# Relational graph attention over edges, then a top-two mixture of experts

A Trainium2 kernel in raw Bass, and a series of changes to it. Each change is traced through the code, then its result is given.

The kernel runs in phases: tables are built, nodes are projected, edge tiles are attended to, the node update is normalised and routed, experts run on scattered rows, and the results are combined. In `edges` each of the 978 steps pairs one tile of 128 edges with one window of 32 nodes, and a running minimum `nm` and the sums in `acc` carry the softmax across steps. Each phase gives each engine that it uses its own instruction stream, most of them driven by `walk`, which unrolls the ends of a range and loops over the middle. Buffers rotate by slot, and counting semaphores order producers against consumers, with DMA completions counted in sixteens. `Scope` closes a phase by clearing its semaphores and passing an all-engine barrier.

## The inputs

The reference program's inputs, by name, type and shape:

~~~text
x: float32 [6250, 256]
src: int32 [100000]
dst: int32 [100000]
edge_type_64: int32 [100000]
L0_gnn_query_emb: float32 [256]
L0_gnn_Wq: float32 [256, 256]
L0_gnn_bq: float32 [256]
L0_gnn_Wk: float32 [256, 256]
L0_gnn_bk: float32 [256]
L0_gnn_Wv: float32 [256, 256]
L0_gnn_bv: float32 [256]
L0_gnn_rel_w: float32 [64, 64]
L0_gnn_Wo: float32 [256, 256]
L0_gnn_bo: float32 [256]
L0_gnn_gamma: float32 [256]
L0_gnn_beta: float32 [256]
L0_ffn_Wr: float32 [256, 8]
L0_ffn_br: float32 [8]
L0_ffn_ln_g: float32 [8, 256]
L0_ffn_ln_b: float32 [8, 256]
L0_ffn_W1: float32 [8, 256, 1024]
L0_ffn_b1: float32 [8, 1024]
L0_ffn_W2: float32 [8, 1024, 256]
L0_ffn_b2: float32 [8, 256]
~~~

## The kernel

This version passes the check below. Parts that the changes do not touch are left out, as marked.

~~~python
import numpy as np
import concourse.bass as bass
from concourse import mybir
from contextlib import ExitStack
F32 = mybir.dt.float32
BF16 = mybir.dt.bfloat16
I32 = mybir.dt.int32
I16 = mybir.dt.int16
U32 = mybir.dt.uint32
ALU = mybir.AluOpType
ACT = mybir.ActivationFunctionType
AX = mybir.AxisListType
P = 128
N_NODES, N_EDGES = 6250, 100000
D = 256
HEADS, HD = 4, 64
N_REL = 64
NT = -(-N_NODES // P)
NPAD = NT * P
WIN = 32
NWIN = NPAD // WIN
WPT = P // WIN
ET = -(-N_EDGES // P) + 1
ET_PAD = -(-ET // P) * P
STEPS = ET + NWIN - 1
STEPS_PAD = -(-STEPS // P) * P
PAD_DST = NPAD - 1
VW = HD + 1
ROW = D + HEADS * VW
QREC = 2 * P
FAR = 1.0e30
FLOOR = 1.0e20
SCALE = 1.0 / HD ** 0.5
SPC = STEPS_PAD // P
EPS = 1e-5
E, H = 8, 1024
KD, KH = D // P, H // P
MT = (2 * NPAD + E * (P - 1)) // P
def wait(eng, sem, value):
    if not (isinstance(value, int) and value <= 0):
        eng.wait_ge(sem, value)
class Step:
    def __init__(self, turn, at, period=4):
        self.period = period
        self.turn = turn + at // period
        self.slot = at % period
        self.n = turn * period + at
        self.par = self.slot % 2
        self.base, self.at = turn, at
    @property
    def quad(self):
        return 2 * self.turn + self.slot // 4
    @property
    def half(self):
        return 2 * self.turn + self.slot // 2
    def __add__(self, k):
        return Step(self.base, self.at + k, self.period)
    def __sub__(self, k):
        return self + (-k)
def walk(eng, first, last, body, period=4, head=1, tail=0):
    start = head
    lead = start * period + first
    turns = (last + 1 - tail - lead) // period
    if turns < 2:
        for n in range(first, last + 1):
            body(Step(0, n, period))
        return
    for n in range(first, lead):
        body(Step(0, n, period))
    with eng.Fori(start, start + turns) as turn:
        for k in range(period):
            body(Step(turn, first + k, period))
    for n in range(lead + turns * period, last + 1):
        body(Step(0, n, period))
def four_values(nc, row, largest):
    return nc.values_load_multi_w_load_instructions(row, engines=[mybir.EngineType.SP], min_val=0, max_val=largest)[1]
class Scope:
    def __init__(self, nc, tag):
        self.nc, self.tag, self.stack, self.sems = nc, tag, ExitStack(), []
    def __enter__(self):
        self.stack.__enter__()
        return self
    def __exit__(self, *a):
        self.nc.clear_and_free_semaphores(self.sems)
        self.nc.all_engine_barrier()
        return self.stack.__exit__(*a)
    def sb(self, name, shape, dt=F32):
        return self.stack.enter_context(self.nc.sbuf_tensor(f"{self.tag}_{name}", shape, dt))
    def ps(self, name, shape):
        bank = self.stack.enter_context(self.nc.psum_tensor(f"{self.tag}_{name}", [P, 512], F32))
        if len(shape) == 2:
            return bank[:, 0:shape[1]]
        return bank[:, 0:shape[1] * shape[2]].rearrange("p (a b) -> p a b", a=shape[1])
    def sem(self, name):
        self.sems.append(self.nc.alloc_semaphore(f"{self.tag}_{name}"))
        return self.sems[-1]
    def block(self):
        return self.nc.Block()
def rows(ap, first, count):
    return ap[bass.ds(first, count), :]
def setup(nc, a, g, s):
    sb, ps, sem = s.sb, s.ps, s.sem
# ... lines 103 to 138 left out
    LOADS = 19
    CH = 15
    with s.block() as block:
        @block.sync
        def _(sp):
# ... lines 144 to 165 left out
            load(g.b2f[:], a["b2"])
            sp.wait_ge(made, 2)
            sp.dma_start(a["wtab"].rearrange("(p c) -> p c", p=P), wi[:]).then_inc(tables_out, 16)
            sp.wait_ge(tables_out, 16)
            sp.dma_start(wrow[:], spread(a["wtab"][0:STEPS])).then_inc(tables_in, 16)
            sp.dma_start(g.wreg[0:1, :], a["wtab"].rearrange("(o n) -> o n", o=1)).then_inc(tables_in, 16)
            sp.wait_ge(last_ok, 1)
            sp.dma_start(a["lasttab"].rearrange("(p c) -> p c", p=P), lasti[:]).then_inc(last_out, 16)
            sp.wait_ge(last_out, 16)
            sp.dma_start(g.lastreg[0:1, :], a["lasttab"][0:NWIN].rearrange("(o n) -> o n", o=1)).then_inc(tables_in, 16)
            sp.wait_ge(r16_ok, 1)
            sp.dma_start(a["dts"].rearrange("(p c) k -> p (c k)", p=P), rec16[:].rearrange("p c k -> p (c k)")).then_inc(dt_out, 16)
            sp.wait_ge(dt_out, 16)
            sp.wait_ge(tables_in, 48)
        @block.gpsimd
        def _(pool):
            made_of = [0]
            def link(ins):
                made_of[0] += 1
                ins.then_inc(g.gp, 1)
                pool.wait_ge(g.gp, made_of[0])
            imprecise = dict(allow_small_or_imprecise_dtypes=True)
            link(pool.iota(sno[:], pattern=[[1, SPC]], base=0, channel_multiplier=SPC, **imprecise))
            link(pool.iota(keyj[:], pattern=[[1, ET - 1]], base=1, channel_multiplier=0, **imprecise))
            link(pool.iota(wno[:], pattern=[[1, 2]], base=0, channel_multiplier=2, **imprecise))
            link(pool.iota(pno[:], pattern=[[0, 1]], base=0, channel_multiplier=1))
            link(pool.iota(g.tileno[:], pattern=[[1, MT]], base=0, channel_multiplier=0, **imprecise))
            link(pool.iota(g.iota8[:], pattern=[[1, E]], base=0, channel_multiplier=0, **imprecise))
            link(pool.memset(g.ident[:], 0.0))
            link(pool.memset(g.tri[:], 1.0))
            link(pool.affine_select(out=g.ident[:], in_=g.ident[:], compare_op=ALU.not_equal, fill=1.0, base=0,
                                    pattern=[[-1, P]], channel_multiplier=1))
            link(pool.affine_select(out=g.tri[:], in_=g.tri[:], compare_op=ALU.is_gt, fill=0.0, base=0,
                                    pattern=[[1, P]], channel_multiplier=-1))
            pool.wait_ge(made, 1)
            for c in range(SPC):
                pool.indirect_dma_start(out=rec[:, c, :], out_offset=None, in_=a["edges"],
                                        in_offset=bass.IndirectOffsetOnAxis(ap=ji[:, c:c + 1], axis=0)).then_inc(recs_in, 16)
        @block.vector
        def _(v):
            v.memset(relt2[:], 0.0).then_inc(zeroed, 1)
            v.memset(zero[:], 0.0).then_inc(zeroed, 1)
            v.memset(g.ones[:], 1.0).then_inc(zeroed, 1)
            v.memset(g.eps[:], EPS).then_inc(zeroed, 1)
            done = [0]
            def link(ins):
                done[0] += 1
                ins.then_inc(chain, 1)
                v.wait_ge(chain, done[0])
            v.wait_ge(first_in, 16)
            v.wait_ge(g.gp, 10)
            link(v.tensor_single_scalar(firstw[:], first[:], 5, ALU.arith_shift_right))
            link(v.tensor_tensor(key[:], firstw[:], keyj[:], ALU.add))
            for c in range(SPC):
                link(v.tensor_scalar(hit[:, 0:ET - 1], key[:], sno[:, c:c + 1], 0.0, ALU.is_le, ALU.add, accum_out=jf[:, c:c + 1]))
            v.tensor_copy(ji[:], jf[:]).then_inc(made, 1)
            link(v.tensor_tensor(wi[:], sno[:], jf[:], ALU.subtract))
            v.tensor_scalar(wi[:], wi[:], float(NWIN - 1), None, ALU.min).then_inc(made, 1)
            link(v.tensor_single_scalar(noi[:], pno[:], WIN - 1, ALU.bitwise_and))
            link(v.tensor_single_scalar(rmi[:], pno[:], N_REL - 1, ALU.bitwise_and))
            link(v.tensor_copy(nof[:], noi[:]))
            link(v.tensor_copy(g.rmod[:], rmi[:]))
            v.wait_ge(loaded, 16 * LOADS)
            v.wait_ge(zeroed, 4)
            v.tensor_scalar(relt2[:], relt2[:], 0.2, None, ALU.mult).then_inc(zeroed, 1)
            for c in range(KD):
                v.tensor_scalar(qwide[:, c, :], g.ones[:], qcol[:, c:c + 1], 0.1, ALU.mult, ALU.mult).then_inc(zeroed, 1)
            v.wait_ge(pe_done, 1)
            link(v.tensor_copy(g.wqr[:].rearrange("p k (c n) -> p k c n", c=2),
                               pw[:].rearrange("p (k c) n -> p k c n", c=2)))
            v.wait_ge(pe_done, 2)
            link(v.tensor_tensor(cq[:], pc[:, 0:4], bqc[:], ALU.add))
            v.tensor_scalar(g.ncq[:], cq[:, 0:2], -SCALE, None, ALU.mult).then_inc(made, 1)
            link(v.tensor_tensor(g.ckv[:], pr[:], bkv[:], ALU.add))
            v.wait_ge(pe_done, 3)
            link(v.tensor_scalar(g.ncqr[:], pc[:, 4:6], -SCALE, None, ALU.mult))
            v.wait_ge(tables_in, 32)
            link(v.tensor_scalar(g.nabs[:], wrow[:], float(WIN), nof[:, 0:1], ALU.mult, ALU.add))
            link(v.tensor_copy(wf[:], wrow[:]))
            link(v.tensor_tensor(hit[:, 1:STEPS], wf[:, 1:STEPS], wf[:, 0:STEPS - 1], ALU.not_equal))
            link(v.tensor_scalar(g.fresh[:, 1:STEPS], hit[:, 1:STEPS], FAR, None, ALU.mult))
            link(v.memset(g.fresh[:, 0:1], FAR))
            for c in range(2):
# ... lines 249 to 257 left out
        def _(pe):
            pe.wait_ge(zeroed, 7)
            for k in range(KD):
                for c in range(2):
                    last = nc.tensor.matmul(pw[:, 2 * k + c, :], wqt[:, c, k * P:(k + 1) * P], relt2[:], start=True, stop=True)
            last.then_inc(pe_done, 1)
            for c in range(4):
                for k in range(KD):
                    w = g.wq if c < 2 else wqp
                    last = nc.tensor.matmul(pc[:, c:c + 1], w[:, k, (c % 2) * P:(c % 2 + 1) * P], qwide[:, k, 0:1],
                                            start=(k == 0), stop=(k == KD - 1))
            for k in range(KD):
                last = nc.tensor.matmul(pr[:], qwide[:, k, :], g.wkv[:, k, :], start=(k == 0), stop=(k == KD - 1))
            last.then_inc(pe_done, 1)
            pe.wait_ge(made, 3)
            for c in range(2):
                last = nc.tensor.matmul(pc[:, 4 + c:5 + c], relt2[:], cq[:, 2 + c:3 + c], start=True, stop=True)
            last.then_inc(pe_done, 1)
            pe.wait_ge(src_ok, 1)
            for c in range(SPC):
                last = nc.tensor.transpose(pidx[c // 4][:, c % 4, :], srcf[:, c, :], g.ident[:])
                if c % 4 == 3:
                    last.then_inc(pidx_ok, 1)
        @block.scalar
        def _(act):
            act.wait_ge(zeroed, 2)
            xs = a["xs"].rearrange("(t p) d -> p t d", p=P)
            for t in range(0, MT, CH):
                n = min(CH, MT - t)
                act.dma_start(xs[:, t:t + n, :], zero[:, None, :].to_broadcast([P, n, D])).then_inc(g.xs_clear, 16)
            act.wait_ge(g.xs_clear, 16 * (-(-MT // CH)))
def nodes(nc, a, g, s):
# ... lines 290 to 310 left out
    with s.block() as block:
        @block.sync
        def _(sp):
            def load(t):
                wait(sp, x1_ok, t.n - 1)
                sp.dma_start(xin[t.slot][:], rows(a["x"], t.n * P, P)).then_inc(x_in[t.slot], 16)
            def store(t):
                sp.wait_ge(kv_ok, t.n + 1)
                sp.dma_start(rows(a["kvtab"], t.n * P, P), kv[t.slot][:]).then_inc(kv_out[t.slot], 16)
                sp.wait_ge(qo_ok, t.n + 1)
                sp.dma_start(a["qtab"][bass.ds(t.n * WPT, WPT), :, :].rearrange("w p n -> p w n"), qo[t.slot][:]).then_inc(qo_out[t.slot], 16)
            load(Step(0, 0, 2))
            load(Step(0, 1, 2))
            def both(t):
                load(t + 2)
                store(t)
            walk(sp, 0, NT - 3, both, period=2)
            store(Step(0, NT - 2, 2))
            store(Step(0, NT - 1, 2))
            for i in range(2):
                n = (NT + 1 - i) // 2
                sp.wait_ge(kv_out[i], 16 * n)
                sp.wait_ge(qo_out[i], 16 * n)
        @block.vector
        def _(v):
# ... lines 336 to 339 left out
            def norm(t):
# ... lines 341 to 351 left out
                v.tensor_scalar(x1s[b][:], xin[b][:], mv[b][:, 0:1], rs[b][:, 0:1],
                                ALU.subtract, ALU.mult).then_inc(x1_ok, 1)
            def keep(t):
                b = t.slot
# ... lines 356 to 369 left out
        def _(pool):
            def keep(t):
                pool.wait_ge(x1_ok, t.n + 1)
                pool.sem_inc(x1_seen, 1)
                pool.tensor_tensor(g.x1[:, bass.ds(t.n * D, D)], x1s[t.slot][:], g.bo[:], ALU.add).then_inc(x1_kept, 1)
            walk(pool, 0, NT - 1, keep, period=2)
        @block.scalar
        def _(act):
# ... lines 378 to 401 left out
            xT_of(Step(0, 0, 2))
            def body(t):
                sd_of(t + 1)
                xT_of(t + 1)
                q_of(t)
# ... lines 407 to 409 left out
        def _(pe):
# ... lines 411 to 431 left out
            def both(t):
                turn_x(t + 1)
                products(t)
            walk(pe, 0, NT - 2, both, period=2)
            products(Step(0, NT - 1, 2))
def edges(nc, a, g, s):
    sb, ps, sem = s.sb, s.ps, s.sem
    two, four, eight = range(2), range(4), range(8)
    ix = [sb(f"ix{i}", [P, 4], I32) for i in two]
    dt = [sb(f"dt{i}", [P, 4, 2, P], I16) for i in two]
    q = [sb(f"q{i}", [P, QREC]) for i in eight]
    kv = [sb(f"kv{i}", [P, ROW]) for i in eight]
# ... lines 444 to 449 left out
    old = [sb(f"old{i}", [P, 1]) for i in two]
    cor = [sb(f"cor{i}", [P, 1]) for i in four]
    pr = [sb(f"pr{i}", [P, P]) for i in two]
    prT = [sb(f"prT{i}", [P, P]) for i in two]
    acc = sb("acc", [P, 8, VW])
    pk = [ps(f"pk{i}", [P, KD, P]) for i in two]
    psc = [ps(f"psc{i}", [P, P]) for i in two]
    ppT = [ps(f"ppT{i}", [P, P]) for i in two]
    pav = [ps(f"pav{i}", [P, VW]) for i in two]
    dt_in = [sem(f"dt_in{i}") for i in two]
    acc_out = [sem(f"acc_out{i}") for i in two]
    q_in = [sem(f"q_in{i}") for i in eight]
    kv_in = [sem(f"kv_in{i}") for i in eight]
    ix_ok, pool_seen, pk_ok, kT_ok, rel_ok, far_ok, sc_ok = (sem(x) for x in (
        "ix_ok", "pool_seen", "pk_ok", "kT_ok", "rel_ok", "far_ok", "sc_ok"))
    msk_ok, nm_ok, old_ok, pr_ok, ppT_ok, prT_ok, av_ok, acc_ok, cor_ok, dve_seen = (sem(x) for x in (
        "msk_ok", "nm_ok", "old_ok", "pr_ok", "ppT_ok", "prT_ok", "av_ok", "acc_ok", "cor_ok", "dve_seen"))
    LAST = STEPS - 1
    with s.block() as block:
        @block.sync
        def _(sp):
            def load_q(t, w):
                wait(sp, sc_ok, t.n - 7)
                sp.dma_start(q[t.slot][:], a["qtab"][bass.ds(w, 1), :, :].rearrange("o p k -> p (o k)")).then_inc(q_in[t.slot], 16)
            windows = []
            def body(t):
                if t.slot % 4 == 0:
                    windows[:] = four_values(nc, g.wreg[0:1, bass.ds(t.n, 4)], NWIN - 1)
                load_q(t, windows[t.slot % 4])
            walk(sp, 0, LAST, body, period=8)
        @block.gpsimd
        def _(pool):
            def gather(t):
                b, half = t.slot, t.slot // 4
                if t.slot % 4 == 0:
                    wait(pool, kv_in[b + 3], t.turn * 16)
                    if not (isinstance(t.n, int) and t.n < 8):
                        pool.sem_inc(pool_seen, 1)
                    pool.tensor_copy(ix[half][:], g.idx[:, bass.ds(t.n, 4)]).then_inc(ix_ok, 1)
                    pool.wait_ge(ix_ok, t.quad + 1)
                    pool.sem_inc(pool_seen, 1)
                wait(pool, av_ok, t.n - 7)
                if not (isinstance(t.n, int) and t.n < 8):
                    pool.sem_inc(pool_seen, 1)
                pool.indirect_dma_start(out=kv[b][:], out_offset=None, in_=a["kvtab"],
                                        in_offset=bass.IndirectOffsetOnAxis(ap=ix[half][:, b % 4:b % 4 + 1], axis=0)).then_inc(kv_in[b], 16)
            walk(pool, 0, LAST, gather, period=8)
        @block.vector
        def _(v):
            v.memset(acc[:, 7, :], 0.0).then_inc(acc_ok, 1)
            v.memset(nm[1][:], 0.0).then_inc(nm_ok, 1)
            def masks(t):
                b, p = t.slot // 4, t.par
                if t.slot % 4 == 0:
                    v.wait_ge(dt_in[b], t.turn * 16 + 16)
                wait(v, sc_ok, t.n - 1)
                v.tensor_scalar(rel[p][:], dt[b][:, t.slot % 4, 1, :], g.rmod[:, 0:1], None, ALU.is_equal).then_inc(rel_ok, 1)
                v.tensor_scalar(far[p][:], dt[b][:, t.slot % 4, 0, :], g.nabs[:, bass.ds(t.n, 1)], FAR, ALU.not_equal, ALU.mult).then_inc(far_ok, 1)
            def maxima(t):
                p = t.par
                wait(v, cor_ok, t.n - 1)
                v.wait_ge(nm_ok, t.n + 1)
                v.tensor_scalar(old[p][:], nm[1 - p][:], g.fresh[:, bass.ds(t.n, 1)], None, ALU.add).then_inc(old_ok, 1)
                v.wait_ge(sc_ok, t.n + 1)
                v.wait_ge(far_ok, t.n + 1)
                v.sem_inc(dve_seen, 1)
                v.tensor_tensor_reduce(out=msk[p][:], in0=psc[p][:], in1=far[p][:], scale=1.0, scalar=FLOOR,
                                       op0=ALU.add, op1=ALU.min, accum_out=mx[p][:]).then_inc(msk_ok, 1)
                v.wait_ge(msk_ok, t.n + 1)
                v.tensor_tensor(nm[p][:], mx[p][:], old[p][:], ALU.min).then_inc(nm_ok, 1)
            def add(t):
                p = t.par
                if t.slot % 4 == 0:
                    wait(v, acc_out[t.slot // 4], t.turn * 16)
                v.wait_ge(av_ok, t.n + 1)
                v.wait_ge(acc_ok, t.n + 1)
                v.scalar_tensor_tensor(out=acc[:, t.slot, :], in0=acc[:, (t.slot - 1) % 8, :], scalar=cor[t.slot % 4][:, 0:1],
                                       in1=pav[p][:], op0=ALU.mult, op1=ALU.add).then_inc(acc_ok, 1)
            at = lambda n: Step(0, n, 8)
            masks(at(0))
            masks(at(1))
            maxima(at(0))
            masks(at(2))
            maxima(at(1))
            def body(t):
                masks(t + 1)
                maxima(t)
                add(t - 2)
            walk(v, 2, LAST - 1, body, period=8)
            maxima(at(LAST))
            for n in range(LAST - 2, LAST + 1):
                add(at(n))
        @block.scalar
        def _(act):
            def k_of(t):
                act.wait_ge(pk_ok, t.n + 1)
                wait(act, sc_ok, t.n - 1)
                act.activation(kT[t.par][:], pk[t.par][:], ACT.Copy).then_inc(kT_ok, 1)
            def weights(t):
                p = t.par
                act.wait_ge(nm_ok, t.n + 2)
                wait(act, ppT_ok, t.n - 1)
                act.activation(pr[p][:], msk[p][:], ACT.Exp, bias=nm[p][:, 0:1], scale=-1.0).then_inc(pr_ok, 1)
                wait(act, acc_ok, t.n - 2)
                act.activation(cor[t.slot % 4][:], old[p][:], ACT.Exp, bias=nm[p][:, 0:1], scale=-1.0).then_inc(cor_ok, 1)
            def w_of(t):
                act.wait_ge(ppT_ok, t.n + 1)
                wait(act, av_ok, t.n - 1)
                act.activation(prT[t.par][:], ppT[t.par][:], ACT.Copy).then_inc(prT_ok, 1)
            def load_dt(t):
                b = t.slot // 4
                wait(act, far_ok, t.n - 4)
                act.dma_start(dt[b][:].rearrange("p s k e -> p (s k e)"),
                             a["dts"][bass.ds(t.n, 4), :].rearrange("(o s) k -> o (s k)", o=1).to_broadcast([P, 4 * 2 * P])).then_inc(dt_in[b], 16)
            def store(t, n=4):
                b = t.slot // 4
                act.wait_ge(acc_ok, t.n + 1 + n)
                act.dma_start(a["acctab"][bass.ds(t.n, n), :, :].rearrange("s p e -> p s e"), acc[:, 4 * b:4 * b + n, :]).then_inc(acc_out[b], 16)
            at = lambda n: Step(0, n, 8)
            load_dt(at(0))
            load_dt(at(4))
            k_of(at(0))
            k_of(at(1))
            weights(at(0))
            def body(t):
                k_of(t + 1)
                weights(t)
                w_of(t - 1)
                if t.slot % 4 == 0 and not (isinstance(t.n, int) and t.n + 4 > LAST):
                    load_dt(t + 4)
                if t.slot % 4 == 2 and not (isinstance(t.n, int) and t.n < 6):
                    store(t - 6)
            walk(act, 1, LAST - 1, body, period=8, tail=8)
            weights(at(LAST))
            w_of(at(LAST - 1))
            w_of(at(LAST))
            assert LAST % 4 == 1
            store(at(LAST - 5))
            store(at(LAST - 1), 2)
            for b in two:
                act.wait_ge(acc_out[b], 16 * ((LAST // 4 + 2 - b) // 2))
        @block.tensor
        def _(pe):
            def turn_k(t):
                b = t.slot
                pe.wait_ge(kv_in[b], t.turn * 16 + 16)
                wait(pe, kT_ok, t.n - 1)
                for c in range(KD):
                    last = nc.tensor.transpose(pk[t.par][:, c, :], kv[b][:, c * P:(c + 1) * P], g.ident[:])
                last.then_inc(pk_ok, 1)
            def scores(t):
                b, p = t.slot, t.par
                pe.wait_ge(q_in[b], t.turn * 16 + 16)
                pe.wait_ge(rel_ok, t.n + 1)
                wait(pe, msk_ok, t.n - 1)
                nc.tensor.matmul(psc[p][:], q[b][:, P:2 * P], rel[p][:], start=True, stop=True)
                pe.wait_ge(kT_ok, t.n + 1)
                for c in range(KD):
                    last = nc.tensor.matmul(psc[p][c * HD:(c + 1) * HD, :], q[b][:, c * HD:(c + 1) * HD], kT[p][:, c, :],
                                            start=False, stop=True, tile_position=(0, c * HD), skip_group_check=True)
                last.then_inc(sc_ok, 1)
            def turn_w(t):
# ... lines 612 to 614 left out
            def sums(t):
                p = t.par
                pe.wait_ge(prT_ok, t.n + 1)
                wait(pe, acc_ok, t.n)
                for h in range(HEADS):
                    last = nc.tensor.matmul(pav[p][h * WIN:(h + 1) * WIN, :], prT[p][:, h * WIN:(h + 1) * WIN],
# ... lines 621 to 629 left out
            turn_w(at(0))
            def body(t):
                turn_k(t + 1)
                scores(t)
                turn_w(t - 1)
                sums(t - 2)
# ... lines 636 to 642 left out
def post(nc, a, g, s):
# ... lines 644 to 672 left out
    t8 = [sb(f"t8{i}", [P, E]) for i in four]
    i8 = [sb(f"i8{i}", [P, E], U32) for i in four]
    pm = [ps(f"pm{i}", [P, 4, P]) for i in two]
    po = [ps(f"po{i}", [P, D]) for i in two]
    pz = [ps(f"pz{i}", [P, KD, P]) for i in two]
    pl = [ps(f"pl{i}", [P, E]) for i in two]
    x_in = [sem(f"x_in{i}") for i in four]
    v_in = [sem(f"v_in{i}") for i in four]
    st_in = [sem(f"st_in{i}") for i in four]
    x2_out = [sem(f"x2_out{i}") for i in four]
    names = ("none", "den", "rden", "msg", "alt", "mix", "pm", "mT", "po", "y", "stats", "mv", "sd", "rs", "yn", "yg",
             "yb2", "x2", "stats2", "mv2", "sd2", "rs2", "z", "vz", "sd3", "rs3", "xn", "pz", "zT", "pl", "lg", "t8", "i8", "keep", "x1s", "seen")
    o = {n: sem(n + "_ok") for n in names}
    dve_seen, pe_seen = sem("dve_seen"), sem("pe_seen")
    lanes = lambda op: (lambda t: op(t) if not isinstance(t.n, int) or 0 <= t.n < NT else None)
    with s.block() as block:
        @block.sync
        def _(sp):
            @lanes
            def load_sums(t):
                wait(sp, o["msg"], t.n - 3)
                lasts = four_values(nc, g.lastreg[0:1, bass.ds(t.n * WPT, WPT)], STEPS - 1)
                for w, last in enumerate(lasts):
                    sp.dma_start(st[t.slot][:, w, :], a["acctab"][bass.ds(last, 1), :, :].rearrange("o p e -> p (o e)")).then_inc(st_in[t.slot], 16)
            walk(sp, 0, NT - 1, load_sums)
        @block.vector
        def _(v):
            @lanes
            def none_of(t):
                v.wait_ge(st_in[t.slot], t.turn * (16 * WPT) + 16 * WPT)
                v.tensor_scalar(none[t.slot][:], st[t.slot][:, :, HD], 0.0, None, ALU.is_equal).then_inc(o["none"], 1)
            @lanes
            def den_of(t):
                v.wait_ge(o["none"], t.n + 1)
                v.tensor_tensor(den[t.slot][:], st[t.slot][:, :, HD], none[t.slot][:], ALU.add).then_inc(o["den"], 1)
            @lanes
            def rden_of(t):
                v.wait_ge(o["den"], t.n + 1)
                v.reciprocal(rden[t.slot][:], den[t.slot][:]).then_inc(o["rden"], 1)
            @lanes
            def alt_of(t):
                b = t.slot
                v.wait_ge(v_in[b], t.turn * (16 * HEADS) + 16 * HEADS)
                v.tensor_tensor(alt[b][:], vin[b][:], none[b][:, :, None].to_broadcast([P, WPT, HD]), ALU.mult).then_inc(o["alt"], 1)
            @lanes
            def msg_of(t):
                b = t.slot
                v.wait_ge(o["rden"], t.n + 1)
                wait(v, o["pm"], t.n - 3)
                v.tensor_tensor(msg[b][:], st[b][:, :, 0:HD], rden[b][:, :, None].to_broadcast([P, WPT, HD]), ALU.mult).then_inc(o["msg"], 1)
            @lanes
            def mix_of(t):
# ... lines 725 to 729 left out
            def y_of(t):
                v.wait_ge(o["po"], t.n + 1)
                v.tensor_tensor(y[t.slot][:], po[t.par], g.x1[:, bass.ds(t.n * D, D)], ALU.add).then_inc(o["y"], 1)
            @lanes
            def stats_of(t):
# ... lines 735 to 746 left out
            def yn_of(t):
                b = t.slot
                v.wait_ge(o["rs"], t.n + 1)
                wait(v, o["yg"], t.n - 3)
                v.tensor_scalar(yn[b][:], y[b][:], mv[b][:, 0:1], rs[b][:, 0:1], ALU.subtract, ALU.mult).then_inc(o["yn"], 1)
            @lanes
            def stats2_of(t):
# ... lines 754 to 765 left out
            def z_of(t):
                b = t.slot
                v.wait_ge(o["rs2"], t.n + 1)
                wait(v, o["pz"], t.n - 3)
                v.tensor_scalar(z[b][:], x2[b][:], mv2[b][:, 0:1], rs2[b][:, 0:1], ALU.subtract, ALU.mult).then_inc(o["z"], 1)
                v.tensor_scalar(vz[b][:], mv2[b][:, 1:2], rs2[b][:, 0:1], rs2[b][:, 0:1], ALU.mult, ALU.mult).then_inc(o["vz"], 1)
            @lanes
# ... lines 773 to 776 left out
            def xn_of(t):
                v.wait_ge(o["rs3"], t.n + 1)
                v.tensor_scalar(g.x1[:, bass.ds(t.n * D, D)], z[t.slot][:], rs3[t.slot][:, 0:1], None, ALU.mult).then_inc(o["xn"], 1)
            @lanes
            def lg_of(t):
# ... lines 782 to 796 left out
            def keep(t):
                v.wait_ge(o["i8"], t.n + 1)
                v.tensor_copy(g.top_i[:, bass.ds(t.n * 2, 2)], i8[t.slot][:, 0:2]).then_inc(o["keep"], 1)
            def body(t):
                none_of(t + 1)
                rs2_of(t - 3)
                rs3_of(t - 4)
                rs_of(t - 1)
                den_of(t + 1)
                z_of(t - 3)
                yn_of(t - 1)
                rden_of(t + 1)
                alt_of(t + 1)
                msg_of(t + 1)
                stats2_of(t - 2)
                xn_of(t - 4)
                mix_of(t + 1)
                mv2_of(t - 2)
                lg_of(t - 4)
                y_of(t)
                t8_of(t - 4)
                stats_of(t)
                i8_of(t - 4)
                mv_of(t)
                keep(t - 4)
            walk(v, -1, NT + 3, body, head=3, tail=5)
        @block.gpsimd
        def _(pool):
            def residual(t):
                b = t.slot
                n1 = t.n + 1
                pool.wait_ge(o["yn"], n1)
                pool.tensor_tensor(yg[b][:], yn[b][:], g.gamma[:], ALU.mult).then_inc(o["yg"], 1)
                pool.wait_ge(o["yg"], n1)
                pool.tensor_tensor(yg[b][:], yg[b][:], g.beta[:], ALU.add).then_inc(o["yb2"], 1)
                pool.wait_ge(o["yb2"], n1)
                pool.sem_inc(o["seen"], 1)
                wait(pool, x2_out[b], t.turn * 16)
                pool.sem_inc(o["seen"], 1)
                wait(pool, o["z"], t.n - 3)
                pool.wait_ge(x_in[b], t.turn * 16 + 16)
                pool.sem_inc(o["seen"], 1)
                pool.tensor_tensor(x2[b][:], yg[b][:], xin[b][:], ALU.add).then_inc(o["x2"], 1)
            walk(pool, 0, NT - 1, residual)
        @block.scalar
        def _(act):
# ... lines 843 to 852 left out
            @lanes
            def store(t):
                act.wait_ge(o["x2"], t.n + 1)
                act.dma_start(rows(a["x2tab"], t.n * P, P), x2[t.slot][:]).then_inc(x2_out[t.slot], 16)
# ... lines 857 to 872 left out
            def zT_of(t):
                act.wait_ge(o["pz"], t.n + 1)
                wait(act, o["pl"], t.n - 1)
                act.activation(zT[t.par][:], pz[t.par], ACT.Copy).then_inc(o["zT"], 1)
            def body(t):
                load_v(t + 3)
                load_x(t + 2)
                sd3_of(t - 3)
                zT_of(t - 3)
                mT_of(t + 1)
                store(t - 2)
                sd2_of(t - 2)
                sd_of(t)
# ... lines 886 to 889 left out
        def _(pe):
# ... lines 891 to 913 left out
            def router(t):
# ... lines 915 to 918 left out
                last.then_inc(o["pl"], 1)
            def body(t):
                turn_z(t - 3)
                turn_m(t + 1)
                router(t - 3)
                out(t + 1)
            walk(pe, -1, NT + 2, body, head=3, tail=4)
def route(nc, a, g, s):
    sb, ps, sem = s.sb, s.ps, s.sem
    C = NT * E
# ... lines 929 to 944 left out
    with s.block() as block:
        @block.vector
        def _(v):
            done = [0]
            def link(ins):
                done[0] += 1
                ins.then_inc(chain, 1)
                v.wait_ge(chain, done[0])
            iota = g.iota8[:, None, :].to_broadcast([P, NT, E])
            choice = g.top_i[:].rearrange("p (t k) -> p k t", k=2)
            logit = g.top_l[:].rearrange("p (t k) -> p k t", k=2)
            v.tensor_tensor(dif[:], logit[:, 1, :], logit[:, 0, :], ALU.subtract).then_inc(dif_ok, 1)
            v.memset(one[:], 1.0)
            v.tensor_tensor(m1[:], iota, choice[:, 0, :, None].to_broadcast([P, NT, E]), ALU.is_equal)
# ... lines 959 to 988 left out
            def stage(t):
                b = t.slot
                wait(v, out[b], t.turn * 32)
                v.tensor_scalar(row[b][:], g.x1[:, bass.ds(t.n * D, D)], 1.0, None, ALU.mult).then_inc(row_ok, 1)
                v.tensor_scalar(ix[b][:], g.pos[:, bass.ds(t.n * 2, 2)], 1.0, None, ALU.mult).then_inc(ix_ok, 1)
            walk(v, 0, NT - 1, stage)
        @block.scalar
        def _(act):
            act.wait_ge(dif_ok, 1)
            act.activation(ex[:], dif[:], ACT.Exp).then_inc(ex_ok, 1)
        @block.tensor
        def _(pe):
            pe.wait_ge(masks_ok, 1)
            flat = both_m[:].rearrange("p t e -> p (t e)")
            nc.tensor.matmul(pin, g.tri[:], flat, start=True, stop=True)
            nc.tensor.matmul(ptot, g.ones[:], flat, start=True, stop=True).then_inc(counts_ok, 1)
        @block.gpsimd
        def _(pool):
            def scatter(t):
                b = t.slot
                pool.wait_ge(row_ok, t.n + 1)
                pool.sem_inc(seen, 1)
                pool.wait_ge(ix_ok, t.n + 1)
                pool.sem_inc(seen, 1)
                for k in range(2):
                    pool.indirect_dma_start(out=a["xs"], out_offset=bass.IndirectOffsetOnAxis(ap=ix[b][:, k:k + 1], axis=0),
                                            in_=row[b][:], in_offset=None).then_inc(out[b], 16)
            walk(pool, 0, NT - 1, scatter)
            for i in range(4):
                pool.wait_ge(out[i], 32 * ((NT + 3 - i) // 4))
def experts(nc, a, g, s):
# ... lines 1020 to 1044 left out
    with s.block() as block:
        @block.sync
        def _(sp):
            sp.wait_ge(split_ok, 1)
            sp.wait_ge(cleared, 2)
            for k in range(3):
                sp.dma_start(b1s[k * E:(k + 1) * E, :], pieces[:, k, 0:H]).then_inc(pieces_in, 16)
                sp.dma_start(b2s[k * E:(k + 1) * E, :], pieces[:, k, H:H + D]).then_inc(pieces_in, 16)
            def load(t):
                e = sp.value_load(g.expert[0:1, bass.ds(t.n, 1)], min_val=0, max_val=E - 1)
                wait(sp, px_ok, t.n - 3)
                sp.dma_start(xs[t.slot][:], rows(a["xs"], t.n * P, P)).then_inc(x_in[t.slot], 16)
                wait(sp, xT_ok, t.n - 3)
                sp.dma_start(gb[t.slot][:], a["lngb"][bass.ds(e, 1), :, :].rearrange("o p k -> p (o k)")).then_inc(x_in[t.slot], 16)
            def store(t):
                sp.wait_ge(y_ok, t.n + 1)
                sp.dma_start(rows(a["ys"], t.n * P, P), y[t.par][:]).then_inc(y_out[t.par], 16)
            for n in four:
                load(Step(0, n))
            def both(t):
                load(t + 4)
                store(t)
            walk(sp, 0, MT - 5, both)
            for n in range(MT - 4, MT):
                store(Step(0, n))
            for i in two:
                sp.wait_ge(y_out[i], 16 * ((MT + 1 - i) // 2))
        @block.gpsimd
        def _(pool):
            for e in range(E):
                pool.dma_start(w1[:, e * KD * H:(e + 1) * KD * H].rearrange("p (c n) -> p c n", c=KD),
                               a["W1"][e, :, :].rearrange("(c p) n -> p c n", p=P)).then_inc(w_in[e], 16)
                pool.dma_start(w2[:, e * KH * D:(e + 1) * KH * D].rearrange("p (c n) -> p c n", c=KH),
                               a["W2"][e, :, :].rearrange("(c p) n -> p c n", p=P)).then_inc(w_in[e], 16)
            pool.memset(pick[:], 0.0).then_inc(pick_ok, 1)
            for k in range(3):
                pool.wait_ge(pick_ok, k + 1)
                pool.affine_select(out=pick[:].rearrange("p (e n) -> p e n", e=E), in_=pick[:].rearrange("p (e n) -> p e n", e=E),
                                   compare_op=ALU.not_equal, fill=1.0, base=-k * E, pattern=[[-1, E], [0, P]],
                                   channel_multiplier=1).then_inc(pick_ok, 1)
            for e in range(E):
                pool.wait_ge(w_in[e], 32)
                pool.sem_inc(w_ready, 1)
        @block.vector
        def _(v):
# ... lines 1090 to 1092 left out
            def link(ins):
                done[0] += 1
                ins.then_inc(chain, 1)
                v.wait_ge(chain, done[0])
# ... lines 1097 to 1124 left out
            xT_of(Step(0, 1))
            def body(t):
                xT_of(t + 1)
                hT_of(t - 1)
                y_of(t - 1)
# ... lines 1130 to 1134 left out
        def _(act):
            def h_of(t):
                b = t.par
                act.wait_ge(ph_ok, t.n + 1)
                wait(act, pt_ok1, t.n - 1)
                act.activation(h[b][:, 0:512], ph[b][0][:], ACT.Gelu)
                act.activation(h[b][:, 512:H], ph[b][1][:], ACT.Gelu).then_inc(h_ok, 1)
            def hT_of(t):
                act.wait_ge(pt_ok1, t.n + 1)
                wait(act, py_ok, t.n - 1)
                act.activation(hT[t.par][:, 4:8, :], pt[1][:], ACT.Copy).then_inc(hT_ok1, 1)
            h_of(Step(0, 0))
            def body(t):
                hT_of(t - 1)
                h_of(t)
            walk(act, 1, MT - 1, body)
            hT_of(Step(0, MT - 1))
        @block.tensor
        def _(pe):
# ... lines 1154 to 1193 left out
            hidden(Step(0, 0), expert(Step(0, 0)))
            def body(t):
                turn_x(t + 1)
                turn_h(t - 1)
                hidden(t, expert(t))
                back(t - 1, expert(t - 1))
# ... lines 1200 to 1205 left out
def combine(nc, a, g, s):
# ... lines 1207 to 1218 left out
    with s.block() as block:
        @block.sync
        def _(sp):
            def load(t):
                wait(sp, m_ok, t.n - 3)
                sp.dma_start(x2[t.slot][:], rows(a["x2tab"], t.n * P, P)).then_inc(x_in[t.slot], 16)
            walk(sp, 0, NT - 1, load)
        @block.gpsimd
        def _(pool):
            def gather(t):
                b = t.slot
                wait(pool, o_ok, t.n - 3)
                pool.sem_inc(seen, 1)
                pool.wait_ge(ix_ok, t.n + 1)
                pool.sem_inc(seen, 1)
                for k, y in enumerate((y1, y2)):
                    pool.indirect_dma_start(out=y[b][:], out_offset=None, in_=a["ys"],
                                            in_offset=bass.IndirectOffsetOnAxis(ap=ix[b][:, k:k + 1], axis=0)).then_inc(y_in[b], 16)
            walk(pool, 0, NT - 1, gather)
        @block.vector
        def _(v):
            def index(t):
                wait(v, y_in[t.slot], t.turn * 32)
                v.tensor_scalar(ix[t.slot][:], g.pos[:, bass.ds(t.n * 2, 2)], 1.0, None, ALU.mult).then_inc(ix_ok, 1)
            def add(t):
                b = t.slot
                v.wait_ge(y_in[b], t.turn * 32 + 32)
                v.wait_ge(x_in[b], t.turn * 16 + 16)
                v.scalar_tensor_tensor(out=m[b][:], in0=y1[b][:], scalar=g.w1[:, bass.ds(t.n, 1)], in1=x2[b][:], op0=ALU.mult, op1=ALU.add).then_inc(m_ok, 1)
                v.wait_ge(m_ok, t.n + 1)
                wait(v, stored[b], t.turn * 16)
                v.scalar_tensor_tensor(out=o[b][:], in0=y2[b][:], scalar=g.w2[:, bass.ds(t.n, 1)], in1=m[b][:], op0=ALU.mult, op1=ALU.add).then_inc(o_ok, 1)
            for n in range(3):
                index(Step(0, n))
            def body(t):
                index(t + 3)
                add(t)
            walk(v, 0, NT - 4, body)
            for n in range(NT - 3, NT):
                add(Step(0, n))
        @block.scalar
        def _(act):
            def store(t):
                act.wait_ge(o_ok, t.n + 1)
                act.dma_start(rows(a["out"], t.n * P, P), o[t.slot][:]).then_inc(stored[t.slot], 16)
            walk(act, 0, NT - 1, store)
            for i in four:
                act.wait_ge(stored[i], 16 * ((NT + 3 - i) // 4))
class Kept:
    pass
def program(nc, a):
    with ExitStack() as whole:
        g = Kept()
        def buf(stack, name, shape, dt=F32):
            return stack.enter_context(nc.sbuf_tensor("g_" + name, shape, dt))
        g.gp = whole.enter_context(nc.semaphore("gp"))
        g.xs_clear = whole.enter_context(nc.semaphore("xs_clear"))
# ... lines 1276 to 1325 left out
def kernel(**inputs):
# ... lines 1327 to 1334 left out
    def swapped(v):
        return np.moveaxis(v.reshape(v.shape[:-1] + (2, 2, HD)), -3, -2).reshape(v.shape)
# ... lines 1337 to 1354 left out
    a = {k: nc.dram_tensor(k, v.shape, mybir.dt.from_np(v.dtype), kind="ExternalInput").ap() for k, v in ins.items()}
    a["out"] = nc.dram_tensor("out", (NPAD, D), F32, kind="ExternalOutput").ap()
    for name, shape, dt in (("kvtab", (NPAD, ROW), F32), ("qtab", (NWIN, P, QREC), F32), ("acctab", (STEPS, P, VW), F32),
                            ("dts", (STEPS_PAD, 2 * P), I16), ("wtab", (STEPS_PAD,), I32), ("lasttab", (2 * P,), I32),
                            ("x2tab", (NPAD, D), F32), ("xs", (MT * P, D), F32), ("ys", (MT * P, D), F32)):
        a[name] = nc.dram_tensor(name, shape, dt, kind="Internal").ap()
# ... lines 1361 to 1364 left out
~~~

## The check

Each version is built for the chip and then run in the instruction-level simulator with its race detector on. The run must end, and the outputs must be finite and agree with the reference within bounds. A version can fail by a data race (a PSUM bank conflict among them), a semaphore race, a deadlock, NaN or inf, wrong values, a read of memory that it has not written, or a refusal by the build. The simulator fills memory that was never written with NaN and refuses most reads of bytes that still belong to an earlier tile.

## Change 1, to the kernel above

~~~diff
--- before.py
+++ after.py
@@ -72,8 +72,6 @@
             body(Step(turn, first + k, period))
     for n in range(lead + turns * period, last + 1):
         body(Step(0, n, period))
-def four_values(nc, row, largest):
-    return nc.values_load_multi_w_load_instructions(row, engines=[mybir.EngineType.SP], min_val=0, max_val=largest)[1]
 class Scope:
     def __init__(self, nc, tag):
         self.nc, self.tag, self.stack, self.sems = nc, tag, ExitStack(), []
@@ -468,15 +466,33 @@
     with s.block() as block:
         @block.sync
         def _(sp):
-            def load_q(t, w):
+            def load_dt(t):
+                b = t.slot // 4
+                wait(sp, far_ok, t.n - 4)
+                sp.dma_start(dt[b][:].rearrange("p s k e -> p (s k e)"),
+                             a["dts"][bass.ds(t.n, 4), :].rearrange("(o s) k -> o (s k)", o=1).to_broadcast([P, 4 * 2 * P])).then_inc(dt_in[b], 16)
+            def load_q(t):
+                w = sp.value_load(g.wreg[0:1, bass.ds(t.n, 1)], min_val=0, max_val=NWIN - 1)
                 wait(sp, sc_ok, t.n - 7)
                 sp.dma_start(q[t.slot][:], a["qtab"][bass.ds(w, 1), :, :].rearrange("o p k -> p (o k)")).then_inc(q_in[t.slot], 16)
-            windows = []
+            def store(t, n=4):
+                b = t.slot // 4
+                sp.wait_ge(acc_ok, t.n + 1 + n)
+                sp.dma_start(a["acctab"][bass.ds(t.n, n), :, :].rearrange("s p e -> p s e"), acc[:, 4 * b:4 * b + n, :]).then_inc(acc_out[b], 16)
             def body(t):
                 if t.slot % 4 == 0:
-                    windows[:] = four_values(nc, g.wreg[0:1, bass.ds(t.n, 4)], NWIN - 1)
-                load_q(t, windows[t.slot % 4])
+                    load_dt(t)
+                load_q(t)
+                if t.slot % 4 == 3 and not (isinstance(t.n, int) and t.n < 11):
+                    store(t - 11)
             walk(sp, 0, LAST, body, period=8)
+            tail = LAST - (LAST % 4) - 8
+            assert LAST % 4 == 1
+            store(Step(0, tail, 8))
+            store(Step(0, tail + 4, 8))
+            store(Step(0, tail + 8, 8), LAST + 1 - (tail + 8))
+            for b in two:
+                sp.wait_ge(acc_out[b], 16 * ((LAST // 4 + 2 - b) // 2))
         @block.gpsimd
         def _(pool):
             def gather(t):
@@ -556,18 +572,7 @@
                 act.wait_ge(ppT_ok, t.n + 1)
                 wait(act, av_ok, t.n - 1)
                 act.activation(prT[t.par][:], ppT[t.par][:], ACT.Copy).then_inc(prT_ok, 1)
-            def load_dt(t):
-                b = t.slot // 4
-                wait(act, far_ok, t.n - 4)
-                act.dma_start(dt[b][:].rearrange("p s k e -> p (s k e)"),
-                             a["dts"][bass.ds(t.n, 4), :].rearrange("(o s) k -> o (s k)", o=1).to_broadcast([P, 4 * 2 * P])).then_inc(dt_in[b], 16)
-            def store(t, n=4):
-                b = t.slot // 4
-                act.wait_ge(acc_ok, t.n + 1 + n)
-                act.dma_start(a["acctab"][bass.ds(t.n, n), :, :].rearrange("s p e -> p s e"), acc[:, 4 * b:4 * b + n, :]).then_inc(acc_out[b], 16)
             at = lambda n: Step(0, n, 8)
-            load_dt(at(0))
-            load_dt(at(4))
             k_of(at(0))
             k_of(at(1))
             weights(at(0))
@@ -575,19 +580,10 @@
                 k_of(t + 1)
                 weights(t)
                 w_of(t - 1)
-                if t.slot % 4 == 0 and not (isinstance(t.n, int) and t.n + 4 > LAST):
-                    load_dt(t + 4)
-                if t.slot % 4 == 2 and not (isinstance(t.n, int) and t.n < 6):
-                    store(t - 6)
-            walk(act, 1, LAST - 1, body, period=8, tail=8)
+            walk(act, 1, LAST - 1, body, period=8)
             weights(at(LAST))
             w_of(at(LAST - 1))
             w_of(at(LAST))
-            assert LAST % 4 == 1
-            store(at(LAST - 5))
-            store(at(LAST - 1), 2)
-            for b in two:
-                act.wait_ge(acc_out[b], 16 * ((LAST // 4 + 2 - b) // 2))
         @block.tensor
         def _(pe):
             def turn_k(t):
@@ -691,8 +687,8 @@
             @lanes
             def load_sums(t):
                 wait(sp, o["msg"], t.n - 3)
-                lasts = four_values(nc, g.lastreg[0:1, bass.ds(t.n * WPT, WPT)], STEPS - 1)
-                for w, last in enumerate(lasts):
+                for w in range(WPT):
+                    last = sp.value_load(g.lastreg[0:1, bass.ds(t.n * WPT + w, 1)], min_val=0, max_val=STEPS - 1)
                     sp.dma_start(st[t.slot][:, w, :], a["acctab"][bass.ds(last, 1), :, :].rearrange("o p e -> p (o e)")).then_inc(st_in[t.slot], 16)
             walk(sp, 0, NT - 1, load_sums)
         @block.vector
~~~

In edges, load_dt and store move from the scalar queue to the sync queue, and there and in load_sums one value_load per index replaces four_values. Two things are to be checked: whether every wait in the sync queue's order of load_dt, load_q and store(t - 11) can be met without a later sync instruction, and whether each block of acc is stored once, tail included, before add overwrites it.

With `LAST` = 977, step n of the sync queue awaits, where n % 4 is 0, `far_ok` at n - 4, that is masks(n - 5), then `sc_ok` at n - 7, that is scores(n - 8), and where n % 4 is 3 `acc_ok` at n - 6. Since add(m) brings `acc_ok` to m + 2, the last means add(n - 8). These need dt and q of steps up to n - 5, issued already. They also need adds up to n - 8; an add(m) that opens a block awaits the store of block m - 8, issued at step m + 3, which is at most n - 5. No wait points forward.

The loop covers steps 8 to 975, so `store(t - 11)` stores blocks 0 to 964. After it `tail` = 968 gives 968, 972 and two entries of 976: 123 blocks in half 0 and 122 in half 1, the counts the final waits use. add(8k) awaits 16k on `acc_out[0]`, exactly k finished stores; add(976) awaits the 122nd, store(968), which awaits add(971). Each block is stored once, before it is overwritten.

Verdict: it passes the check.

Result: the version passed the check.

## Change 2, on top of change 1

~~~diff
--- before.py
+++ after.py
@@ -217,8 +217,7 @@
             for c in range(SPC):
                 link(v.tensor_scalar(hit[:, 0:ET - 1], key[:], sno[:, c:c + 1], 0.0, ALU.is_le, ALU.add, accum_out=jf[:, c:c + 1]))
             v.tensor_copy(ji[:], jf[:]).then_inc(made, 1)
-            link(v.tensor_tensor(wi[:], sno[:], jf[:], ALU.subtract))
-            v.tensor_scalar(wi[:], wi[:], float(NWIN - 1), None, ALU.min).then_inc(made, 1)
+            v.tensor_tensor(wi[:], sno[:], jf[:], ALU.subtract).then_inc(made, 1)
             link(v.tensor_single_scalar(noi[:], pno[:], WIN - 1, ALU.bitwise_and))
             link(v.tensor_single_scalar(rmi[:], pno[:], N_REL - 1, ALU.bitwise_and))
             link(v.tensor_copy(nof[:], noi[:]))
~~~

In setup, the clamp of wi to NWIN - 1 is removed, and the subtraction that writes wi now increments made itself, without link. Two things are to be checked: whether every entry of wtab that is used, through g.wreg or otherwise, is at most NWIN - 1 without the clamp, and whether made reaches 2 only once wi holds its final values for the DMA into wtab.

`sno` numbers the steps s from 0 to 1023, and `jf` counts the 782 keys that are at most s. Key j is `firstw` plus j, for j from 1 to 782. Node numbers end at `PAD_DST` = 6271, and 6271 >> 5 is 195, so key j is at most 195 + j. For s from 195 to 977 at least s - 195 keys are counted, so `wi` = s - `jf` is at most 195; below 195 it is at most s. Entries 978 to 1023 do pass 195, up to 241, but `wrow` takes `a["wtab"][0:STEPS]`, and `load_q` reads `g.wreg` one entry at a time up to `LAST` = 977. `NWIN - 1` is 195, so the bound of `value_load` holds.

The copy to `ji` brings `made` to 1 and the subtraction brings it to 2 on completion. Vector instructions run in strict FIFO order, and the third increment, at `g.ncq`, stands further down that queue. The last `link` has already waited for `jf`. The dropped `link` ordered the clamp's read of `wi`, and `sp.wait_ge(made, 2)` now follows the only write.

Verdict: it passes the check.

Result: the version passed the check.

## Change 3, to the kernel above

~~~diff
--- before.py
+++ after.py
@@ -691,8 +691,8 @@
             @lanes
             def load_sums(t):
                 wait(sp, o["msg"], t.n - 3)
-                lasts = four_values(nc, g.lastreg[0:1, bass.ds(t.n * WPT, WPT)], STEPS - 1)
-                for w, last in enumerate(lasts):
+                for w in range(WPT):
+                    last = sp.value_load(g.lastreg[0:1, bass.ds(t.n * WPT + w, 1)], min_val=0, max_val=STEPS - 1)
                     sp.dma_start(st[t.slot][:, w, :], a["acctab"][bass.ds(last, 1), :, :].rearrange("o p e -> p (o e)")).then_inc(st_in[t.slot], 16)
             walk(sp, 0, NT - 1, load_sums)
         @block.vector
~~~

In post, load_sums reads each index from g.lastreg with its own value_load just before the DMA that uses it, instead of four at once through four_values. Two things are to be checked: whether each DMA into st[t.slot] addresses the acctab row of its own window's last, and whether st_in[t.slot] rises by 16 * WPT per tile, as none_of expects.

For tile n and window w the index is read from `g.lastreg[0:1, bass.ds(t.n * WPT + w, 1)]`, and the DMA that follows writes `st[t.slot][:, w, :]` from `bass.ds(last, 1)`. `WPT` is 4 and `NT` is 49, so the entries run from 0 to 48 * 4 + 3 = 195, the `NWIN` = 196 entries loaded in `setup`. There `sp.wait_ge(tables_in, 48)` covers the three table loads of 16. Each `last` is used before the next iteration loads another, so every DMA takes its own window's row.

Each DMA raises `st_in[t.slot]` by 16, four per tile, which is 64. Tiles of one slot are four apart, so after turn k the count is 64k + 64, the value `none_of` awaits. Tile n + 4 cannot add to it early: `wait(sp, o["msg"], t.n - 3)` holds its DMAs until `msg_of` of tile n is done, and that comes after `den_of`, `none_of` and the wait of `none_of` on `st_in`. The same wait protects `st` from being overwritten under its readers.

Verdict: it passes the check.

Result: the version passed the check.
